# Retention phase: order of the TensorE waits around the feed-forward up projection, and order of ScalarE's y evacuation against the q high-part copy

A Trainium2 kernel in raw Bass, reviewed for correctness before it was run.

## The reference

~~~python
import numpy as np
import jax
import jax.numpy as jnp
def _softmax(x, axis=-1):
    return jax.nn.softmax(x, axis=axis)
def _gelu(x):
    return jax.nn.gelu(x, approximate=True)
def _silu(x):
    return jax.nn.silu(x)
def _sigmoid(x):
    return jax.nn.sigmoid(x)
def _layernorm(x, axis=-1, eps=1e-05):
    m = jnp.mean(x, axis=axis, keepdims=True)
    v = jnp.var(x, axis=axis, keepdims=True)
    return (x - m) / jnp.sqrt(v + eps)
def _scatter_add(tgt, idx, src, axis=0):
    return tgt.at[idx].add(src)
def _segment_sum(src, seg, n):
    return jax.ops.segment_sum(src, seg, n)
kernel_name = 'mk_recurrent_d1_jaxref_r8_5cf872'
def setup_inputs(seed: int=0):
    np.random.seed(seed)
    _w = jnp.asarray
    def _L0_attn_setup():
        import jax, jax.numpy as jnp
        import numpy as np
        NHEADS = 16
        SCALE_BASE = 64
        GN_EPS = 1e-05
        def rotate_every_two(x):
            x1 = x[..., ::2]
            x2 = x[..., 1::2]
            return jnp.stack((-x2, x1), axis=-1).reshape(x.shape)
        def xpos_apply(x, downscale, offset=0):
            B, T, C = x.shape
            half = C // 2
            scale_vec = (jnp.arange(0, C, 2, dtype=jnp.float32) + 0.4 * C) / (1.4 * C)
            min_pos = -(T + offset) // 2
            max_pos = T + offset + min_pos
            power = jnp.arange(min_pos, max_pos, dtype=jnp.float32) / SCALE_BASE
            scale = scale_vec[None, :] ** power[:, None]
            L = scale.shape[0]
            inv_freq = 1.0 / 10000.0 ** (jnp.arange(half, dtype=jnp.float32) / half)
            sinusoid = jnp.arange(L, dtype=jnp.float32)[:, None] * inv_freq[None, :]
            sin, cos = (jnp.sin(sinusoid), jnp.cos(sinusoid))
            if L > T:
                scale, sin, cos = (scale[-T:], sin[-T:], cos[-T:])
            if downscale:
                scale = 1.0 / scale
            sin = jnp.repeat(sin * scale, 2, axis=-1)
            cos = jnp.repeat(cos * scale, 2, axis=-1)
            return x * cos + rotate_every_two(x) * sin
        def decay_mask(nheads, T):
            gamma = 1.0 - 2.0 ** (-5.0 - jnp.arange(nheads, dtype=jnp.float32))
            idx = jnp.arange(T)
            diff = idx[:, None] - idx[None, :]
            keep = diff >= 0
            m = gamma[:, None, None] ** jnp.where(keep, diff, 0).astype(jnp.float32)
            return jnp.where(keep[None, :, :], m, 0.0)
        key = jax.random.key(seed)
        ks = jax.random.split(key, 6)
        B, T, C = (2, 256, 128)
        w_std = 0.02
        return {'x': jax.random.normal(ks[0], (B, T, C), jnp.float32), 'w_qkvff': jax.random.normal(ks[1], (5 * C, C), jnp.float32) * w_std, 'w_gated': jax.random.normal(ks[2], (C, C), jnp.float32) * w_std, 'b_gated': jnp.zeros((C,), jnp.float32), 'w_proj': jax.random.normal(ks[3], (C, C), jnp.float32) * w_std, 'b_proj': jnp.zeros((C,), jnp.float32), 'gn_w': jnp.ones((C,), jnp.float32), 'gn_b': jnp.zeros((C,), jnp.float32), 'w_ff': jax.random.normal(ks[4], (C, 2 * C), jnp.float32) * w_std, 'rms_w': jnp.ones((C,), jnp.float32)}
    _L0_attn_in = _L0_attn_setup()
    def _L0_ffn_setup():
        import jax, jax.numpy as jnp
        import numpy as np
        TOP_K = 4
        N_GROUP = 4
        TOPK_GROUP = 2
        ROUTED_SCALING = 2.5
        def _route(x, gate_weight):
            scores = jax.nn.sigmoid(x @ gate_weight.T)
            T, E = scores.shape
            gs = E // N_GROUP
            top2, _ = jax.lax.top_k(scores.reshape(T, N_GROUP, gs), 2)
            group_scores = top2.sum(-1)
            _, gidx = jax.lax.top_k(group_scores, TOPK_GROUP)
            gmask = jax.nn.one_hot(gidx, N_GROUP, dtype=jnp.float32).sum(1)
            smask = jnp.repeat(gmask, gs, axis=1) > 0.5
            masked = jnp.where(smask, scores, 0.0)
            topk_idx = jax.lax.top_k(masked, TOP_K)[1]
            topk_w = jnp.take_along_axis(scores, topk_idx, axis=1)
            topk_w = topk_w / (topk_w.sum(-1, keepdims=True) + 1e-20)
            topk_w = topk_w * ROUTED_SCALING
            combine = jnp.zeros((T, E), jnp.float32).at[jnp.arange(T)[:, None], topk_idx].add(topk_w)
            return combine
        key = jax.random.key(seed)
        ks = jax.random.split(key, 6)
        B, S, H = (2, 128, 128)
        E, I, Is = (16, 64, 256)
        g = lambda k, shape, scale: jax.random.normal(k, shape, dtype=jnp.float32) * scale
        return {'hidden_states': g(ks[0], (B, S, H), 1.0), 'gate_weight': g(ks[1], (E, H), 0.02), 'expert_up': g(ks[2], (E, H, I), 0.02), 'expert_down': g(ks[3], (E, I, H), 0.02), 'shared_up': g(ks[4], (H, Is), 0.02), 'shared_down': g(ks[5], (Is, H), 0.02)}
    _L0_ffn_in = _L0_ffn_setup()
    _d = {'L0_attn_x': _L0_attn_in['x'], 'L0_attn_w_qkvff': _L0_attn_in['w_qkvff'], 'L0_attn_w_gated': _L0_attn_in['w_gated'], 'L0_attn_b_gated': _L0_attn_in['b_gated'], 'L0_attn_w_proj': _L0_attn_in['w_proj'], 'L0_attn_b_proj': _L0_attn_in['b_proj'], 'L0_attn_gn_w': _L0_attn_in['gn_w'], 'L0_attn_gn_b': _L0_attn_in['gn_b'], 'L0_attn_w_ff': _L0_attn_in['w_ff'], 'L0_attn_rms_w': _L0_attn_in['rms_w'], 'L0_ffn_gate_weight': _L0_ffn_in['gate_weight'], 'L0_ffn_expert_up': _L0_ffn_in['expert_up'], 'L0_ffn_expert_down': _L0_ffn_in['expert_down'], 'L0_ffn_shared_up': _L0_ffn_in['shared_up'], 'L0_ffn_shared_down': _L0_ffn_in['shared_down']}
    _x0 = _d['L0_attn_x']
    _d['L0_attn_x'] = jax.random.normal(jax.random.fold_in(jax.random.key(seed), 1), (16, 512, 128), dtype=_x0.dtype)
    del _x0
    return _d
def reference(L0_attn_x, L0_attn_w_qkvff, L0_attn_w_gated, L0_attn_b_gated, L0_attn_w_proj, L0_attn_b_proj, L0_attn_gn_w, L0_attn_gn_b, L0_attn_w_ff, L0_attn_rms_w, L0_ffn_gate_weight, L0_ffn_expert_up, L0_ffn_expert_down, L0_ffn_shared_up, L0_ffn_shared_down):
    def _L0_attn_ref(x, w_qkvff, w_gated, b_gated, w_proj, b_proj, gn_w, gn_b, w_ff, rms_w):
        import jax, jax.numpy as jnp
        import numpy as np
        NHEADS = 16
        SCALE_BASE = 64
        GN_EPS = 1e-05
        def rotate_every_two(x):
            x1 = x[..., ::2]
            x2 = x[..., 1::2]
            return jnp.stack((-x2, x1), axis=-1).reshape(x.shape)
        def xpos_apply(x, downscale, offset=0):
            B, T, C = x.shape
            half = C // 2
            scale_vec = (jnp.arange(0, C, 2, dtype=jnp.float32) + 0.4 * C) / (1.4 * C)
            min_pos = -(T + offset) // 2
            max_pos = T + offset + min_pos
            power = jnp.arange(min_pos, max_pos, dtype=jnp.float32) / SCALE_BASE
            scale = scale_vec[None, :] ** power[:, None]
            L = scale.shape[0]
            inv_freq = 1.0 / 10000.0 ** (jnp.arange(half, dtype=jnp.float32) / half)
            sinusoid = jnp.arange(L, dtype=jnp.float32)[:, None] * inv_freq[None, :]
            sin, cos = (jnp.sin(sinusoid), jnp.cos(sinusoid))
            if L > T:
                scale, sin, cos = (scale[-T:], sin[-T:], cos[-T:])
            if downscale:
                scale = 1.0 / scale
            sin = jnp.repeat(sin * scale, 2, axis=-1)
            cos = jnp.repeat(cos * scale, 2, axis=-1)
            return x * cos + rotate_every_two(x) * sin
        def decay_mask(nheads, T):
            gamma = 1.0 - 2.0 ** (-5.0 - jnp.arange(nheads, dtype=jnp.float32))
            idx = jnp.arange(T)
            diff = idx[:, None] - idx[None, :]
            keep = diff >= 0
            m = gamma[:, None, None] ** jnp.where(keep, diff, 0).astype(jnp.float32)
            return jnp.where(keep[None, :, :], m, 0.0)
        B, T, C = x.shape
        H = NHEADS
        hd = C // H
        nrm = jnp.sqrt(jnp.sum(x * x, axis=-1, keepdims=True)) * C ** (-0.5)
        x_ = x / jnp.maximum(nrm, 1e-08) * rms_w
        qkvff = jnp.einsum('btc,oc->bto', x_, w_qkvff)
        q, k, v, ff = jnp.split(qkvff, [C, 2 * C, 3 * C], axis=-1)
        q = xpos_apply(q, downscale=False)
        k = xpos_apply(k, downscale=True)
        q = q.reshape(B, T, H, hd).transpose(0, 2, 1, 3)
        k = k.reshape(B, T, H, hd).transpose(0, 2, 1, 3)
        v = v.reshape(B, T, H, hd).transpose(0, 2, 1, 3)
        scores = jnp.einsum('bhtd,bhsd->bhts', q, k) * hd ** (-0.5)
        scores = scores * decay_mask(H, T)[None]
        y = jnp.einsum('bhts,bhsd->bhtd', scores, v)
        yg = y.transpose(0, 2, 1, 3).reshape(B * T, H, hd)
        mu = jnp.mean(yg, axis=-1, keepdims=True)
        var = jnp.mean((yg - mu) ** 2, axis=-1, keepdims=True)
        yg = (yg - mu) / jnp.sqrt(var + GN_EPS)
        y = yg.reshape(B * T, C) * gn_w + gn_b
        y = y.reshape(B, T, C)
        y = jax.nn.silu(jnp.einsum('btc,oc->bto', x, w_gated) + b_gated) * y
        y = jnp.einsum('btc,oc->bto', y, w_proj) + b_proj
        ff_out = jnp.einsum('bte,ce->btc', jax.nn.gelu(ff, approximate=False), w_ff)
        return x + ff_out + y
    def _L0_ffn_ref(hidden_states, gate_weight, expert_up, expert_down, shared_up, shared_down):
        import jax, jax.numpy as jnp
        import numpy as np
        TOP_K = 4
        N_GROUP = 4
        TOPK_GROUP = 2
        ROUTED_SCALING = 2.5
        def _route(x, gate_weight):
            scores = jax.nn.sigmoid(x @ gate_weight.T)
            T, E = scores.shape
            gs = E // N_GROUP
            top2, _ = jax.lax.top_k(scores.reshape(T, N_GROUP, gs), 2)
            group_scores = top2.sum(-1)
            _, gidx = jax.lax.top_k(group_scores, TOPK_GROUP)
            gmask = jax.nn.one_hot(gidx, N_GROUP, dtype=jnp.float32).sum(1)
            smask = jnp.repeat(gmask, gs, axis=1) > 0.5
            masked = jnp.where(smask, scores, 0.0)
            topk_idx = jax.lax.top_k(masked, TOP_K)[1]
            topk_w = jnp.take_along_axis(scores, topk_idx, axis=1)
            topk_w = topk_w / (topk_w.sum(-1, keepdims=True) + 1e-20)
            topk_w = topk_w * ROUTED_SCALING
            combine = jnp.zeros((T, E), jnp.float32).at[jnp.arange(T)[:, None], topk_idx].add(topk_w)
            return combine
        B, S, H = hidden_states.shape
        x = hidden_states.reshape(-1, H)
        combine = _route(x.astype(jnp.float32), gate_weight)
        up = jnp.einsum('th,ehi->eti', x, expert_up)
        down = jnp.einsum('eti,eih->eth', jax.nn.silu(up), expert_down)
        moe_out = jnp.einsum('te,eth->th', combine, down)
        shared = jax.nn.silu(x @ shared_up) @ shared_down
        return (moe_out + shared).reshape(B, S, H)
    x = L0_attn_x
    xn = _layernorm(x, axis=-1)
    s = _L0_attn_ref(xn, L0_attn_w_qkvff, L0_attn_w_gated, L0_attn_b_gated, L0_attn_w_proj, L0_attn_b_proj, L0_attn_gn_w, L0_attn_gn_b, L0_attn_w_ff, L0_attn_rms_w)
    g = _silu(_L0_ffn_ref(xn, L0_ffn_gate_weight, L0_ffn_expert_up, L0_ffn_expert_down, L0_ffn_shared_up, L0_ffn_shared_down))
    x = x + s * g
    return x
_drawn_inputs = setup_inputs
def setup_inputs(seed=0):
    import zlib
    import numpy as np
    out = dict(_drawn_inputs(seed))
    spreads = {'L0_attn_b_gated': (0.0, 0.8),
     'L0_attn_b_proj': (0.0, 0.8),
     'L0_attn_gn_w': (1.0, 0.6),
     'L0_attn_gn_b': (0.0, 0.8),
     'L0_attn_rms_w': (1.0, 0.6)}
    factors = {'L0_attn_w_qkvff': 8.0,
     'L0_attn_w_gated': 8.0,
     'L0_attn_w_proj': 8.0,
     'L0_attn_w_ff': 8.0,
     'L0_ffn_gate_weight': 5.645,
     'L0_ffn_expert_up': 4.934,
     'L0_ffn_expert_down': 4.9,
     'L0_ffn_shared_up': 3.088,
     'L0_ffn_shared_down': 3.035}
    for name, (base, spread) in spreads.items():
        noise = np.random.default_rng([zlib.crc32(name.encode()), seed]).standard_normal(out[name].shape)
        drawn = base * np.exp(spread * noise) if base else spread * noise
        out[name] = jnp.asarray(drawn.astype(out[name].dtype))
    for name, factor in factors.items():
        out[name] = (out[name] * factor).astype(out[name].dtype)
    return out
~~~

## The kernel before

This version passed the check below.

Parts that the change does not touch are left out, as marked.

~~~python
from contextlib import ExitStack
import numpy as np
import concourse.bass as bass
from concourse import mybir
P = 128
ALU = mybir.AluOpType
ACT = mybir.ActivationFunctionType
AX = mybir.AxisListType.X
F32 = mybir.dt.float32
F32R = mybir.dt.float32r
F16 = mybir.dt.float16
I32 = mybir.dt.int32
HEADS = 16
HD = 8
GROUPS = 4
CHUNK = 32
T = 512
CHUNKS = T // CHUNK
TILES = T // P
LN_EPS = 1e-5
GN_EPS = 1e-5
EXPERTS = 16
TOP_K = 4
TOPK_GROUP = 2
N_GROUP = 4
ROUTED_SCALING = 2.5
Q, QS, K, KS, V, FF, GATED, SHARED, MOE = 0, 1, 2, 3, 4, 5, 7, 8, 10
N_UP = 18
RMS_BLOCKS = 7
D_MOE, D_SHARED, D_FF, D_PROJ = 0, 8, 10, 12
N_DOWN = 13
N_SPLIT = 10
SCRATCH = 15
XPARTS = 4
PARTS = ((0, 0), (0, 1), (1, 0))
ROUTE_STEPS = 15
FILLER, MARK = -1.0, -3.0
def shape_tables():
    C = P
# ... lines 40 to 42 left out
    inv_freq = 1.0 / 10000.0 ** (np.arange(C // 2) / (C // 2))
    angle = t[None, :] * inv_freq[ch // 2][:, None]
    sign = np.where(ch % 2 == 0, -1.0, 1.0)[:, None]
    gamma = 1.0 - 2.0 ** (-5.0 - ch // HD)
    local = np.arange(T) % CHUNK
    base = gamma * scale_vec[ch // 2] ** (1 / 64.0)
    grow = base[:, None] ** (local[None, :] + 1.0)
    cos, sin = np.cos(angle), np.sin(angle) * sign
    rope = np.stack([cos * grow * HD ** -0.5, sin * grow * HD ** -0.5, cos / grow, sin / grow], 1)
    in_group = (ch // HD) % 4
    decay = base ** CHUNK
    col = np.arange(32)
    same_head = in_group[:, None] == (col // HD)[None, :]
    state_mask = same_head * decay[:, None]
    carry = np.repeat(np.repeat(decay[:, None], 32, 1)[:, :, None], CHUNKS, 2)
    carry[:, :, 0] = 0.0
    causal = (ch % CHUNK)[:, None] <= np.arange(CHUNK)[None, :]
    head_of = in_group[:, None] == np.arange(4)[None, :]
    router = np.zeros((P, 8, P))
    for m in range(8):
# ... lines 63 to 71 left out
def wait(engine, semaphore, value):
    if not isinstance(value, int) or value > 0:
        engine.wait_ge(semaphore, value)
class Shared:
    pass
def build(nc, x, w_up, w_down, w_gate, vecs, t_rope, t_state, t_carry, t_causal, t_head,
          t_router, t_ident, out):
    rows = x.shape[0]
    NB = rows // T
    NT = rows // P
    g = Shared()
    with ExitStack() as ctx, ExitStack() as early:
        def sb(name, shape, dt=F32):
            return ctx.enter_context(nc.sbuf_tensor(name, shape, dt))
        def sb_early(name, shape, dt=F32):
            return early.enter_context(nc.sbuf_tensor(name, shape, dt))
        def sem(name):
            return ctx.enter_context(nc.semaphore(name))
# ... lines 90 to 113 left out
        g.banks = ctx.enter_context(nc.psum_tensor("banks", [P, 8, T], F32))
# ... lines 115 to 148 left out
        with nc.Block() as block:
# ... lines 150 to 180 left out
            def _(dve):
# ... lines 182 to 195 left out
                dve.wait_ge(s_up_raw, 32)
                nc.vector.tensor_scalar(up_raw[:, 0:RMS_BLOCKS * P], up_raw[:, 0:RMS_BLOCKS * P], vec[:, 0:1], None,
                                        ALU.mult).then_inc(s_rms_fold, 1)
                dve.wait_ge(s_rms_fold, 1)
# ... lines 200 to 205 left out
                step(nc.vector.tensor_reduce(v_mean, v_w, AX, ALU.add))
                step(nc.vector.tensor_scalar(v_mean, v_mean, 1.0 / HD, None, ALU.mult))
                nc.vector.tensor_tensor(v_w, v_w, v_mean.unsqueeze(2).broadcast_to([P, HEADS, HD]),
                                        ALU.subtract).then_inc(s_fold, 1)
                statistics(1)
                dve.wait_ge(s_amax_all, 1)
                step(nc.vector.tensor_scalar(power, amax_all, 2.0 ** -60, None, ALU.max))
                step(nc.vector.tensor_scalar(power.bitcast(I32), power.bitcast(I32), 0x7F800000, None, ALU.bitwise_and))
                step(nc.vector.reciprocal(inverse, power))
                nc.vector.tensor_tensor(both, power[:, 0:1], power[:, 1:2], ALU.mult).then_inc(s_step, 1)
                steps[0] += 1
                nc.vector.tensor_scalar(up_raw[:, Q * P:K * P], up_raw[:, Q * P:K * P], inverse[:, 0:1], None, ALU.mult)
                nc.vector.tensor_scalar(up_raw[:, K * P:V * P], up_raw[:, K * P:V * P], inverse[:, 1:2], None,
                                        ALU.mult).then_inc(s_fold, 1)
                dve.wait_ge(s_ctab, 32)
                dve.wait_ge(s_step, steps[0])
                nc.vector.tensor_scalar(causal[:, :], causal[:, :], both, None, ALU.mult).then_inc(s_tab_scaled, 1)
                nc.vector.tensor_scalar(state_mask[:, :], state_mask[:, :], both, None, ALU.mult).then_inc(s_tab_scaled, 1)
                statistics(2)
                dve.wait_ge(s_hi, 1)
# ... lines 226 to 233 left out
                step(nc.vector.tensor_tensor(var_eps, b[:, :, 2], b[:, :, 5], ALU.add))
                nc.vector.tensor_scalar(row_mean[:, :], mean_sum, 0.5, None, ALU.mult).then_inc(s_step, 1)
                steps[0] += 1
                step(nc.vector.scalar_tensor_tensor(mean_gap, mean_gap, 0.25, mean_gap, ALU.mult, ALU.mult))
                nc.vector.scalar_tensor_tensor(var, var_eps, 1.0 / P, mean_gap, ALU.mult, ALU.add).then_inc(s_var, 1)
                dve.wait_ge(s_var, 1)
                nc.vector.tensor_scalar(var_eps, var, LN_EPS, None, ALU.add).then_inc(s_var, 1)
                dve.wait_ge(s_hi, 2)
                nc.vector.tensor_tensor(down[1][:, :], down_raw, down[0][:, :].bitcast(F32), ALU.subtract).then_inc(s_split, 1)
# ... lines 243 to 246 left out
                step(nc.vector.tensor_tensor(nrm, two_std[:, NT:2 * NT], row_rstd[:, :], ALU.mult))
                step(nc.vector.tensor_scalar(nrm, nrm, 1e-8, None, ALU.max))
                step(nc.vector.reciprocal(row_rms[:, :], nrm))
                dve.wait_ge(s_tab_scaled, 2)
# ... lines 251 to 253 left out
def attend(nc, sem, g):
    with ExitStack() as ctx:
        attend_in(nc, sem, g, lambda name, shape, dt=F32: ctx.enter_context(nc.sbuf_tensor(name, shape, dt)))
def attend_in(nc, sem, g, sb):
    NB, banks, up, down = g.NB, g.banks, g.up, g.down_whole
    xn_all, y_all, skip_all, comb_all, y_var = g.xn_all, g.y_all, g.skip_all, g.comb_all, g.y_var
    ident, rope, vec, vexp = g.ident, g.rope, g.vec, g.vexp
    def part(at, count=1):
        return g.scratch[:, at * T:(at + count) * T]
    xn, xn_t = part(0), part(1)
    ff = part(2, 2)
    cosine, sine = part(4), part(5)
    q_t, k_t = part(6), part(7)
    k_rows, v_rows = part(8), part(9)
    probs = part(10, 4)
    u_in = xs = y_sq = part(14)
    states = sb("states", [P, T])[:, :]
    xs_t = [sb("xs_t_hi", [P, T], F32R)[:, :], sb("xs_t_lo", [P, T], F32R)[:, :]]
    q_16 = sb("q_16", [P, 2, T], F16)
    k_16 = sb("k_16", [P, 2, T], F16)
    k_heads = sb("k_heads", [P, 2, 4 * T], F16)
    SLOTS = EXPERTS + 4
    score = sb("score", [P, TILES * EXPERTS])[:, :]
    pairs = sb("pairs", [P, TILES * N_GROUP, 6])
    sums = sb("sums", [P, TILES, N_GROUP + 6])
    group_marked = sb("group_marked", [P, TILES, N_GROUP + 6])
    small = sb("small", [P, 3, TILES])
    kept = sb("kept", [P, TILES, SLOTS])
    marked = sb("marked", [P, TILES, SLOTS])
    largest = sb("largest", [P, TILES, 8])
    s_norm = sem("a_rows_normed")
    s_norm_s = sem("a_rows_rms_normed")
    s_tr = sem("a_transposed")
    s_xnt = sem("a_xn_t_ready")
    s_xst = sem("a_xs_t_ready")
    s_keep = sem("a_xn_t_kept")
    s_gate = sem("a_logits_ready")
    s_score = sem("a_gate_scores_ready")
    s_route = sem("a_route_step")
    s_filled = sem("a_fillers_set")
    s_ffup = sem("a_ff_up_done")
    s_gelu = sem("a_gelu_ready")
    s_ffdn = sem("a_ff_down_done")
    s_skip = sem("a_skip_kept")
    s_kp = sem("a_k_projected")
    s_kr = sem("a_k_rotated")
    s_kt = sem("a_k_t_ready")
    s_kp16 = sem("a_k_parts")
    s_kl16 = sem("a_k_low_part")
    s_kh = sem("a_k_heads_ready")
    s_qp = sem("a_q_projected")
    s_qr = sem("a_q_rotated")
    s_qt = sem("a_q_t_ready")
    s_qp16 = sem("a_q_high_part")
    s_ql16 = sem("a_q_low_part")
    s_vp = sem("a_v_projected")
    s_vr = sem("a_v_rows_ready")
    s_vx = sem("a_v_expanded")
    s_ktr = sem("a_k_transposed")
    s_krow = sem("a_k_rows_ready")
    s_u = sem("a_updates_done")
    s_um = sem("a_updates_masked")
    s_st = sem("a_states_ready")
    s_sc = sem("a_scores_done")
    s_p = sem("a_probs_ready")
    s_y = sem("a_y_done")
    s_yk = sem("a_y_kept")
    s_yv = sem("a_y_variances")
    s_split, s_weights, s_tables, s_zero = g.s_split, g.s_weights, g.s_tables, g.s_zero
    def split_matmul(out, block, rhs, start=True):
        for i, (a, c) in enumerate(PARTS):
            last = nc.tensor.matmul(out, up[a][:, block * P:(block + 1) * P], rhs[c],
                                    start=start and i == 0, stop=i == 2)
        return last
    with nc.Block() as block:
        @block.sync
        def _(sp):
            with sp.Fori(0, NB) as b:
                wait(sp, s_xnt, b + 1)
                wait(sp, s_norm, b + 1)
                sp.dma_start(xn_all[:, bass.ds(b * T, T)], xn_t).then_inc(s_keep, 16)
            sp.wait_ge(s_keep, 16 * NB)
        @block.tensor
        def _(pe):
            pe.wait_ge(s_split, 3)
            pe.wait_ge(s_weights, 32)
            pe.wait_ge(s_tables, 48)
            def transposes(b):
                wait(pe, s_norm, b + 1)
                wait(pe, s_qr, 2 * b)
                for j in range(TILES):
                    nc.tensor.transpose(banks[:, 4, j * P:(j + 1) * P], xn[:, j * P:(j + 1) * P], ident[:, :])
                wait(pe, s_norm_s, b + 1)
                for j in range(TILES):
                    last = nc.tensor.transpose(banks[:, 5, j * P:(j + 1) * P], xs[:, j * P:(j + 1) * P], ident[:, :])
                last.then_inc(s_tr, 1)
            def feed_forward_up(b):
                wait(pe, s_xst, 2 * b + 2)
                wait(pe, s_krow, b)
                wait(pe, s_vr, b)
                for k in range(2):
                    split_matmul(banks[:, 6 + k, :], FF + k, xs_t).then_inc(s_ffup, 1)
            def project_k(b):
                wait(pe, s_xnt, b + 1)
                split_matmul(banks[:, 4, :], K, xs_t)
                split_matmul(banks[:, 5, :], KS, xs_t).then_inc(s_kp, 1)
            def feed_forward_down(b):
                for k in range(2):
                    last = nc.tensor.matmul(banks[:, 6, :], down[:, k * P:(k + 1) * P],
                                            ff[:, k * T:(k + 1) * T], start=k == 0, stop=k == 1)
                last.then_inc(s_ffdn, 1)
            def gate(b):
                wait(pe, s_gelu, 2 * b + 2)
                for j in range(TILES):
                    last = nc.tensor.matmul(banks[:, 7, j * EXPERTS:(j + 1) * EXPERTS], xn_t[:, j * P:(j + 1) * P],
                                            g.gate_w[:, :], start=True, stop=True)
                last.then_inc(s_gate, 1)
            def project_q(b):
                wait(pe, s_kr, 2 * b + 2)
                split_matmul(banks[:, 4, :], Q, xs_t)
                split_matmul(banks[:, 5, :], QS, xs_t).then_inc(s_qp, 1)
            def project_v(b):
                wait(pe, s_score, b + 1)
                for j in range(TILES):
                    for i, (a, c) in enumerate(PARTS):
                        last = nc.tensor.matmul(banks[:, 7, j * P:(j + 1) * P], xs_t[a][:, j * P:(j + 1) * P],
                                                up[c][:, V * P:(V + 1) * P], start=i == 0, stop=i == 2)
                last.then_inc(s_vp, 1)
            def k_by_rows(b):
                wait(pe, s_kt, b + 1)
                wait(pe, s_skip, b + 1)
                for j in range(TILES):
                    last = nc.tensor.transpose(banks[:, 6, j * P:(j + 1) * P], k_t[:, j * P:(j + 1) * P], ident[:, :])
                last.then_inc(s_ktr, 1)
            def wait_for_state_updates(b):
                wait(pe, s_krow, b + 1)
                wait(pe, s_vr, b + 1)
                wait(pe, s_yk, 2 * b)
            def state_updates(b):
                for j in range(TILES):
                    for c in range(4):
                        for h in range(GROUPS):
                            rows = slice(32 * c, 32 * c + 32)
                            cols = slice(j * P + 32 * h, j * P + 32 * h + 32)
                            last = nc.tensor.matmul(banks[32 * h:32 * h + 32, c, 32 * j:32 * j + 32],
                                                    k_rows[rows, cols], v_rows[rows, cols], start=True, stop=True)
                last.then_inc(s_u, 1)
            def scores(b, groups):
                wait(pe, s_kh, b + 1)
                wait(pe, s_qp16, b + 1)
                wait(pe, s_ql16, b + 1)
                wait(pe, s_um, b + 1)
                for h in groups:
                    for n in range(CHUNKS):
                        rows, cols = slice(32 * h, 32 * h + 32), slice(CHUNK * n, CHUNK * n + CHUNK)
                        for i, (a, c) in enumerate(PARTS):
                            last = nc.tensor.matmul(banks[:, h, cols], k_heads[rows, a, n * P:(n + 1) * P],
                                                    q_16[rows, c, cols], start=i == 0, stop=i == 2)
                    last.then_inc(s_sc, 1)
            def outputs_of_chunks(b, groups):
                wait(pe, s_st, b + 1)
                wait(pe, s_vx, b + 1)
                for h in groups:
                    wait(pe, s_p, 4 * b + h + 1)
                    for n in range(CHUNKS):
                        j, c = n // 4, n % 4
                        nc.tensor.matmul(banks[32 * c:32 * c + 32, h, 32 * j:32 * j + 32],
                                         probs[:, h * T + CHUNK * n:h * T + CHUNK * n + CHUNK],
                                         vexp[:, n * P + 32 * h:n * P + 32 * h + 32],
                                         start=j == 0, stop=n == 0, skip_group_check=True)
            def outputs_of_states(b):
                st = states.rearrange("p (e n) -> p e n", n=CHUNKS)
                for n in range(1, CHUNKS):
                    j, c = n // 4, n % 4
                    for h in range(GROUPS):
                        rows = slice(32 * h, 32 * h + 32)
                        last = nc.tensor.matmul(banks[32 * c:32 * c + 32, h, 32 * j:32 * j + 32],
                                                q_t[rows, CHUNK * n:CHUNK * n + CHUNK], st[rows, :, n - 1],
                                                start=False, stop=True, skip_group_check=True)
                last.then_inc(s_y, 1)
            transposes(0)
            feed_forward_up(0)
            project_k(0)
            gate(0)
            feed_forward_down(0)
            project_q(0)
            project_v(0)
            k_by_rows(0)
            transposes(1)
            def body(b, last=False):
                wait_for_state_updates(b)
                feed_forward_up(b + 1)
                state_updates(b)
                project_k(b + 1)
                scores(b, (0, 1))
                gate(b + 1)
                scores(b, (2,))
                feed_forward_down(b + 1)
                scores(b, (3,))
                outputs_of_chunks(b, (0, 1))
                project_q(b + 1)
                outputs_of_chunks(b, (2, 3))
                project_v(b + 1)
                if not last:
                    transposes(b + 2)
                k_by_rows(b + 1)
                outputs_of_states(b)
            body(0)
            with pe.Fori(1, NB - 2) as b:
                body(b)
            body(NB - 2, True)
            wait_for_state_updates(NB - 1)
            nc.tensor.transpose(banks[:, 5, 0:P], xn[:, 0:P], ident[:, :])
            state_updates(NB - 1)
            scores(NB - 1, range(GROUPS))
            outputs_of_chunks(NB - 1, range(GROUPS))
            outputs_of_states(NB - 1)
        @block.scalar
        def _(act):
            vx = vexp[:, :].rearrange("p (j c g h e) -> p j c g h e", j=TILES, c=4, g=GROUPS, h=4)
            vr = v_rows.rearrange("p (j g h e) -> p j g h e", j=TILES, g=GROUPS, h=4)
            def norm_s(b):
                wait(act, s_norm, b + 1)
                wait(act, s_tr, b)
                wait(act, s_st, b - 1)
                for j in range(TILES):
                    last = nc.scalar.activation(xs[:, j * P:(j + 1) * P], xn[:, j * P:(j + 1) * P], ACT.Copy,
                                                scale=g.row_rms[:, bass.ds(b * TILES + j, 1)])
                last.then_inc(s_norm_s, 1)
            def x_by_channels(b):
                wait(act, s_tr, b + 1)
                wait(act, s_keep, b * 16)
                wait(act, s_gate, b)
                wait(act, s_skip, b)
                wait(act, s_vp, b)
                nc.scalar.copy(xs_t[0], banks[:, 5, :]).then_inc(s_xst, 1)
                nc.scalar.copy(xn_t, banks[:, 4, :]).then_inc(s_xnt, 1)
            def gelu(b):
                wait(act, s_ffdn, b)
                for k in range(2):
                    wait(act, s_ffup, 2 * b + k + 1)
                    nc.scalar.activation(ff[:, k * T:(k + 1) * T], banks[:, 6 + k, :], ACT.Gelu).then_inc(s_gelu, 1)
            def gate_scores(b):
                wait(act, s_gate, b + 1)
                wait(act, s_route, b * ROUTE_STEPS)
                nc.scalar.activation(score, banks[:, 7, 0:TILES * EXPERTS], ACT.Sigmoid).then_inc(s_score, 1)
            def high_part_k(b):
                wait(act, s_kt, b + 1)
                wait(act, s_kh, b)
                nc.scalar.copy(k_16[:, 0, :], k_t).then_inc(s_kp16, 1)
            def high_part_q(b):
                wait(act, s_qt, b + 1)
                wait(act, s_sc, 4 * b)
                nc.scalar.copy(q_16[:, 0, :], q_t).then_inc(s_qp16, 1)
            def rows_of_v(b):
                wait(act, s_vp, b + 1)
                wait(act, s_u, b)
                nc.scalar.copy(v_rows, banks[:, 7, :]).then_inc(s_vr, 1)
            def rows_of_k(b):
                wait(act, s_ktr, b + 1)
                wait(act, s_u, b)
                nc.scalar.copy(k_rows, banks[:, 6, :]).then_inc(s_krow, 1)
            def expand_v(b):
                wait(act, s_vr, b + 1)
                wait(act, s_y, b)
                for h in range(4):
                    for c in range(4):
                        last = nc.scalar.copy(vx[32 * h:32 * h + 32, :, c, :, h, :], vr[32 * c:32 * c + 32, :, :, h, :])
                last.then_inc(s_vx, 1)
            def keep_y(b, last=False):
                wait(act, s_y, b + 1)
                y_b = banks[:, 0:4, 0:P].rearrange("p g (j e) -> p j g e", j=TILES)
                nc.scalar.copy(y_all[:, bass.ds(b * T, T)].rearrange("p (j g e) -> p j g e", j=TILES, g=GROUPS),
                               y_b).then_inc(s_yk, 1)
                wait(act, s_tr, NB if last else b + 3)
                nc.scalar.activation(y_sq.rearrange("p (j g e) -> p j g e", j=TILES, g=GROUPS),
                                     y_b, ACT.Square).then_inc(s_yk, 1)
            act.wait_ge(s_zero, 1)
            norm_s(0)
            x_by_channels(0)
            gelu(0)
            gate_scores(0)
            high_part_k(0)
            high_part_q(0)
            rows_of_v(0)
            rows_of_k(0)
            norm_s(1)
            x_by_channels(1)
            def body(b, last=False):
                expand_v(b)
                gelu(b + 1)
                gate_scores(b + 1)
                high_part_k(b + 1)
                if not last:
                    norm_s(b + 2)
                rows_of_v(b + 1)
                if not last:
                    x_by_channels(b + 2)
                rows_of_k(b + 1)
                high_part_q(b + 1)
                keep_y(b, last)
            body(0)
            with act.Fori(1, NB - 2) as b:
                body(b)
            body(NB - 2, True)
            expand_v(NB - 1)
            keep_y(NB - 1, True)
        @block.vector
        def _(dve):
            row_mean, row_rstd = g.row_mean, g.row_rstd
            def norm_rows(b):
                wait(dve, s_tr, b)
                for j in range(TILES):
                    tile = xn_all[:, bass.ds(b * T + j * P, P)]
                    mean = row_mean[:, bass.ds(b * TILES + j, 1)]
                    last = nc.vector.tensor_scalar(xn[:, j * P:(j + 1) * P], tile, mean,
                                                   row_rstd[:, bass.ds(b * TILES + j, 1)], ALU.subtract, ALU.mult)
                last.then_inc(s_norm, 1)
            def split_x(b):
                wait(dve, s_xst, 2 * b + 1)
                nc.vector.tensor_tensor(xs_t[1], banks[:, 5, :], xs_t[0].bitcast(F32), ALU.subtract).then_inc(s_xst, 1)
            def rotate(b, s_projected, s_rotated, at):
                wait(dve, s_projected, b + 1)
                if at == 0:
                    wait(dve, s_kt, b + 1)
                else:
                    wait(dve, s_qt, b)
                nc.vector.tensor_tensor(cosine, banks[:, 4, :], rope[:, at, :], ALU.mult).then_inc(s_rotated, 1)
                nc.vector.tensor_tensor(sine, banks[:, 5, :], rope[:, at + 1, :], ALU.mult).then_inc(s_rotated, 1)
            def expand_k(b):
                wait(dve, s_kp16, b + 1)
                wait(dve, s_kl16, b + 1)
                wait(dve, s_sc, 4 * b)
                heads = k_heads[:, :, :].rearrange("p w (n h s) -> p (w n) h s", h=4, s=CHUNK)
                k_chunks = k_16[:, :, :].rearrange("p w (n s) -> p (w n) s", s=CHUNK)
                for h in range(4):
                    last = nc.vector.tensor_scalar(heads[:, :, h, :], k_chunks, g.head_of[:, h:h + 1], None, ALU.mult)
                last.then_inc(s_kh, 1)
            def keep_skip(b):
                wait(dve, s_ffdn, b + 1)
                wait(dve, s_xnt, b + 1)
                nc.vector.scalar_tensor_tensor(skip_all[:, bass.ds(b * T, T)], banks[:, 6, :], vec[:, 4:5], xn_t,
                                               ALU.add, ALU.add).then_inc(s_skip, 1)
            def carry_states(b):
                wait(dve, s_u, b + 1)
                wait(dve, s_st, b)
                wait(dve, s_yv, b)
                nc.vector.tensor_tensor(u_in.rearrange("p (e j c) -> p j c e", e=32, j=TILES),
                                        banks[:, 0:4, 0:P].rearrange("p c (j e) -> p j c e", j=TILES),
                                        g.state_mask[:, :].unsqueeze(1).unsqueeze(1).broadcast_to([P, TILES, 4, 32]),
                                        ALU.mult).then_inc(s_um, 1)
                wait(dve, s_um, b + 1)
                wait(dve, s_y, b)
                nc.vector.tensor_tensor_scan(states, g.carry[:, :], u_in, 0.0, ALU.mult, ALU.add).then_inc(s_st, 1)
            def mask_scores(b, groups):
                for h in groups:
                    wait(dve, s_sc, 4 * b + h + 1)
                    wait(dve, s_y, b)
                    nc.vector.tensor_tensor(probs[:, h * T:(h + 1) * T].rearrange("p (n t) -> p n t", t=CHUNK),
                                            banks[:, h, :].rearrange("p (n t) -> p n t", t=CHUNK),
                                            g.causal[:, :].unsqueeze(1).broadcast_to([P, CHUNKS, CHUNK]),
                                            ALU.mult).then_inc(s_p, 1)
            def variances(b):
                wait(dve, s_yk, 2 * b + 2)
                nc.vector.tensor_reduce(y_var[:, bass.ds(b * (TILES * HEADS), TILES * HEADS)],
                                        y_sq.rearrange("p (h e) -> p h e", e=HD), AX, ALU.add).then_inc(s_yv, 1)
            def choose_experts(b, steps, part):
                def step(instruction):
                    instruction.then_inc(s_route, 1)
                    steps[0] += 1
                    dve.wait_ge(s_route, b * ROUTE_STEPS + steps[0])
                total, inverse, tiny = (small[:, i, :] for i in range(3))
                def mark(values, marked, width, count):
                    nc.vector.memset(tiny, 1e-20)
                    for j in range(TILES):
                        last = nc.vector.max(largest[:, j, :], values[:, j, 0:width])
                    step(last)
                    step(nc.vector.memset(largest[:, :, count:8], FILLER))
                    nc.vector.memset(tiny, 1e-20)
                    for j in range(TILES):
                        last = nc.vector.match_replace(marked[:, j, :], largest[:, j, :], values[:, j, :], MARK)
                    step(last)
                if part == 0:
                    wait(dve, s_score, b + 1)
                    s4 = score.rearrange("p (g e) -> p g e", e=4)
                    nc.vector.tensor_tensor(pairs[:, :, 0:3], s4[:, :, 0:3], s4[:, :, 1:4], ALU.add)
                    nc.vector.tensor_tensor(pairs[:, :, 3:5], s4[:, :, 0:2], s4[:, :, 2:4], ALU.add)
                    step(nc.vector.tensor_tensor(pairs[:, :, 5:6], s4[:, :, 0:1], s4[:, :, 3:4], ALU.add))
                    step(nc.vector.tensor_reduce(sums[:, :, 0:N_GROUP],
                                                 pairs[:, :, :].rearrange("p (t g) e -> p t g e", g=N_GROUP), AX, ALU.max))
                    mark(sums, group_marked, 8, TOPK_GROUP)
                    step(nc.vector.tensor_scalar(sums[:, :, 0:N_GROUP], group_marked[:, :, 0:N_GROUP],
                                                 MARK / 2 + FILLER / 2, None, ALU.is_lt))
                    step(nc.vector.tensor_tensor(kept[:, :, 0:EXPERTS].rearrange("p t (g e) -> p t g e", e=4),
                                                 score.rearrange("p (t g e) -> p t g e", g=N_GROUP, e=4),
# ... lines 649 to 678 left out
            def body(b, last=False):
# ... lines 680 to 682 left out
                rotate(b + 1, s_kp, s_kr, 2)
                if not last:
                    norm_rows(b + 2)
                mask_scores(b, (2,))
# ... lines 687 to 690 left out
                expand_k(b + 1)
                if not last:
                    split_x(b + 2)
                choose_experts(b + 1, steps, 1)
# ... lines 695 to 725 left out
def combine(nc, sem, g):
    with ExitStack() as ctx:
        combine_in(nc, sem, g, lambda name, shape, dt=F32: ctx.enter_context(nc.sbuf_tensor(name, shape, dt)))
def combine_in(nc, sem, g, sb):
# ... lines 730 to 744 left out
    N_MOE, N_SH = 8, 2
    N_BLK = N_MOE + N_SH
    U, B, O, G, YT, CT = 0, 2, 4, 5, 6, 7
# ... lines 748 to 774 left out
    s_out = sem("c_out_stored")
    def sequences(engine, body, end=None):
        body(0, True)
        body(1, False)
        with engine.Fori(2, NB) as b:
            body(b, False)
        if end is not None:
            end(NB - 1)
    with nc.Block() as block:
        @block.sync
        def _(sp):
            def body(b, first):
                if not first:
                    wait(sp, s_res, b)
                sp.dma_start(x_in.rearrange("p (j c) -> p j c", c=P), x_rows[:, bass.ds(b * TILES, TILES), :]
# ... lines 790 to 792 left out
        def _(pool):
# ... lines 794 to 802 left out
            def body(b, first):
# ... lines 804 to 806 left out
                wait(pool, s_yt, b + 1)
                if not first:
                    wait(pool, s_pr, b)
                nc.gpsimd.tensor_tensor(y_gated, gated, y_t, ALU.mult).then_inc(s_yg, 1)
                for k in range(2, N_BLK):
                    low_part(b, k)
                    if k == 5 and not first:
                        store(b - 1)
            sequences(pool, body, store)
            pool.wait_ge(s_out, 16 * NB)
        @block.tensor
        def _(pe):
            pe.wait_ge(s_zero, 1)
            def by_rows(b):
# ... lines 821 to 823 left out
                last.then_inc(s_bt, 1)
            def split_matmul(out, block, rhs):
                for i, (a, c) in enumerate(PARTS):
                    last = nc.tensor.matmul(out, up[a][:, block * P:(block + 1) * P], rhs[c], start=i == 0, stop=i == 2)
                return last
            def block_up(b, k):
                wait(pe, s_silu, b * N_BLK + k - 1)
                split_matmul(banks[:, U + k % 2, :], SHARED + k, x_t).then_inc(s_up, 1)
            def spread(b, first, m):
                if not (first and m < 2):
                    wait(pe, s_h, b * N_MOE + m - 1)
                nc.tensor.matmul(banks[:, B + m % 2, :], router[:, m * P:(m + 1) * P], comb_t,
# ... lines 836 to 846 left out
            def body(b, first):
                wait(pe, s_xhi, b + 1)
                wait(pe, s_xlo, b + 1)
                block_up(b, 0)
                if not first:
                    block_down(b - 1, N_BLK - 2)
                block_up(b, 1)
                wait(pe, s_cp, 2 * b + 2)
                if not first:
                    wait(pe, s_res, b - 1)
                for j in range(TILES):
                    last = nc.tensor.transpose(banks[0:2 * EXPERTS, CT, j * P:(j + 1) * P],
                                               comb_parts[:, j * 2 * EXPERTS:(j + 1) * 2 * EXPERTS], ident[:, :])
                last.then_inc(s_ct, 1)
                if not first:
                    last_blocks(b - 1)
                    wait(pe, s_tot, b)
                split_matmul(banks[:, G, :], GATED, x_t).then_inc(s_gp, 1)
                block_up(b, 2)
                wait(pe, s_ctr, b + 1)
                spread(b, first, 0)
                wait(pe, s_yn, b + 1)
                if not first:
                    wait(pe, s_yt, b)
                for j in range(TILES):
# ... lines 872 to 874 left out
                spread(b, first, 1)
                if not first:
                    wait(pe, s_g, b)
                block_down(b, 0)
                if not first:
                    by_rows(b - 1)
                for k in range(4, N_BLK):
# ... lines 882 to 895 left out
        def _(act):
            nc.scalar.activation(y_std[:, :], y_std[:, :], ACT.Sqrt, bias=g.eps[:, 0:1], scale=1.0 / HD).then_inc(s_std, 1)
            def block_silu(b, first, k):
# ... lines 899 to 902 left out
                else:
                    m = k - N_SH
                    if not (first and m < 2):
                        wait(act, s_h, b * N_MOE + m - 1)
                    nc.scalar.activation(act_out[m % 2], banks[:, U + k % 2, :], ACT.Silu).then_inc(s_silu, 1)
# ... lines 908 to 918 left out
            def body(b, first):
                wait(act, s_up, b * N_BLK)
                wait(act, s_gp, b)
                nc.scalar.copy(x_t[0], xn_all[:, bass.ds(b * T, T)]).then_inc(s_xhi, 1)
                if not first:
                    high_part(b - 1, N_BLK - 1)
                block_silu(b, first, 0)
# ... lines 926 to 930 left out
                high_part(b, 1)
                if not first:
                    silu_of_sum(b - 1)
                wait(act, s_gp, b + 1)
# ... lines 935 to 947 left out
        def _(dve):
# ... lines 949 to 961 left out
            def body(b, first):
# ... lines 963 to 975 left out
                nc.vector.tensor_tensor(yn.rearrange("p (h e) -> p h e", e=HD),
                                        y_all[:, bass.ds(b * T, T)].rearrange("p (h e) -> p h e", e=HD),
                                        y_rstd.unsqueeze(2).broadcast_to([P, TILES * HEADS, HD]), ALU.mult).then_inc(s_yn, 1)
                if not first:
                    multiply(b - 1)
                for m in range(N_MOE):
# ... lines 982 to 985 left out
                    nc.vector.tensor_tensor(hidden[k % 2], act_out[m % 2], banks[:, B + m % 2, :],
                                            ALU.mult).then_inc(s_h, 1)
                    if m == 2 and not first:
                        residual(b - 1)
                    if m == 6:
# ... lines 991 to 998 left out
def kernel(**inputs):
# ... lines 1000 to 1004 left out
    C = 128
# ... lines 1006 to 1018 left out
    args = [nc.dram_tensor(k, v.shape, _mybir.dt.from_np(v.dtype), kind="ExternalInput").ap() for k, v in arrays.items()]
    out = nc.dram_tensor("out", arrays["x"].shape, _mybir.dt.from_np(_np.dtype("float32")), kind="ExternalOutput").ap()
# ... lines 1021 to 1024 left out
~~~

## The change

The change shortens the stall between one sequence and the next in the attention loop. TensorE now starts the first half of the next sequence's feed-forward up projection, in bank 6, before it waits for y of the previous sequence to leave banks 0 to 3; the second half still follows that wait. ScalarE evacuates and squares y as soon as the outputs are done, and makes the fp16 high part of the next q afterwards. The arithmetic stays the same.

~~~diff
--- before.py
+++ after.py
@@ -346,14 +346,16 @@
                 wait(pe, s_norm_s, b + 1)
                 for j in range(TILES):
                     last = nc.tensor.transpose(banks[:, 5, j * P:(j + 1) * P], xs[:, j * P:(j + 1) * P], ident[:, :])
                 last.then_inc(s_tr, 1)
-            def feed_forward_up(b):
+            def feed_forward_up(b, updated=None):
                 wait(pe, s_xst, 2 * b + 2)
                 wait(pe, s_krow, b)
                 wait(pe, s_vr, b)
-                for k in range(2):
-                    split_matmul(banks[:, 6 + k, :], FF + k, xs_t).then_inc(s_ffup, 1)
+                split_matmul(banks[:, 6, :], FF, xs_t).then_inc(s_ffup, 1)
+                if updated is not None:
+                    wait_for_state_updates(updated)
+                split_matmul(banks[:, 7, :], FF + 1, xs_t).then_inc(s_ffup, 1)
             def project_k(b):
                 wait(pe, s_xnt, b + 1)
                 split_matmul(banks[:, 4, :], K, xs_t)
                 split_matmul(banks[:, 5, :], KS, xs_t).then_inc(s_kp, 1)
@@ -440,10 +442,9 @@
             project_v(0)
             k_by_rows(0)
             transposes(1)
             def body(b, last=False):
-                wait_for_state_updates(b)
-                feed_forward_up(b + 1)
+                feed_forward_up(b + 1, b)
                 state_updates(b)
                 project_k(b + 1)
                 scores(b, (0, 1))
                 gate(b + 1)
@@ -549,10 +550,10 @@
                 rows_of_v(b + 1)
                 if not last:
                     x_by_channels(b + 2)
                 rows_of_k(b + 1)
+                keep_y(b, last)
                 high_part_q(b + 1)
-                keep_y(b, last)
             body(0)
             with act.Fori(1, NB - 2) as b:
                 body(b)
             body(NB - 2, True)
~~~

## The check

The check is the build for the chip, then a run in the instruction-level simulator with its race detector on. The run must end, and the outputs must be finite and agree with the reference within bounds. The ways it can end:

A. it passes
B. a data race: two accesses to the same memory (SBUF, PSUM or DRAM) that nothing orders, a PSUM bank conflict among them
C. a semaphore race: a wait that different increments can meet, or an increment or clear that is not ordered with a wait and can change what the wait sees
D. deadlock or hang: instructions wait on each other for ever, whether the build finds the cycle, the simulator stops, or the run times out
E. NaN or inf turns up in an output or on the way
F. wrong values: finite, but they differ from the reference by more than the check allows
G. a read of memory that was never written or still holds another tile's data, or an access out of bounds
H. the build refuses the kernel: no space, an operand or instruction that the hardware rules do not allow, or a check of the builder such as low-precision accumulation
I. the chip stops the program with an error

## The review, before the run

Two orderings are relaxed: the first `FF` matmul against `s_yk`, and `keep_y(b)` against `high_part_q(b+1)`.

**Bank 6, the place that moved.** `split_matmul(banks[:, 6, :], FF, xs_t)` for b+1 now precedes `wait(pe, s_yk, 2 * b)`.
- The last reader of bank 6 is `rows_of_k(b)`, which raises `s_krow` to b+1. `feed_forward_up(b+1)` still waits for that through `wait(pe, s_krow, b)`.
- The earlier reader, `keep_skip(b)`, is covered because `k_by_rows(b)` waited for `s_skip` b+1.
- The operands `xs_t` are guarded by `s_xst` at 2(b+1)+2.
- `s_yk` protects only banks 0 to 3. ScalarE reading those while TensorE writes bank 6 is no bank conflict.

**Bank 7.** Its reader `rows_of_v(b)` is ordered by `s_vr` b+1, awaited at the top.

**Banks 0 to 3.** `state_updates(b)` still comes after `wait_for_state_updates(b)`. `keep_y(b-1)` has raised `s_yk` to 2b only when both its copy and its Square are done. A full-array matmul still stands between that wait and the tiled matmuls, as the transpose does in the tail.

**Counts.**
- `s_ffup` still rises twice per sequence, bank 6 first, as `gelu` expects with 2b+k+1.
- At b=0 the `s_yk` value is the int 0 and `wait` skips it.
- `updated=0` passes `is not None`. The prologue's `feed_forward_up(0)` passes nothing.
- `wait_for_state_updates` is defined later in the function but before the first call, so the closure resolves.
- The register form inside `Fori` is the old expression. The repeated `s_krow` and `s_vr` waits are harmless.

**Deadlock on ScalarE.**
- `keep_y(b)` waits for `s_y` b+1 and `s_tr` b+3. In TensorE's `body(b)`, `transposes(b+2)` precedes `outputs_of_states(b)`, so the second follows from the first. In the last trip the value is NB, already reached.
- The question is whether `s_y` b+1 can need `high_part_q(b+1)`. That copy waits for `s_qt` b+2, a rewrite of the single `q_t` buffer. `outputs_of_states(b)` reads `q_t`, so in a version free of races the rewrite already follows `s_y` b+1. `keep_y` therefore never waits on anything behind the q copy.
- `scores(b)` needs `s_qp16` b+1, which is issued in trip b-1 after `keep_y(b-1)`. That one needs only TensorE's trip b-1. There is no cycle.

**Scratch part 14 (`u_in = xs = y_sq`).** The earlier Square writes it after three events:
- The scan has read `u_in`: `s_st`, then TensorE's wait, then `s_y`.
- `transposes(b+2)` has read `xs`: `s_tr`.
- `variances(b-1)` has read the old squares: `s_yv` is awaited in `carry_states(b)`.

`carry_states(b+1)` still waits for `s_yv` b+1. None of this used the `s_qt` wait that formerly came first.

**`q_t` and `q_16` after the later copy.**
- `s_yk` no longer implies `s_qp16`, so a hidden user could have leaned on it. TensorE does not: `scores` waits for `s_qp16` and `s_ql16` itself.
- The next rewrite of `q_t` must follow `outputs_of_states(b+1)`, which follows `scores(b+1)` and so the copy.
- Overwriting `q_16[:, 0]` is guarded by `s_sc` at 4(b+1).

**Least trusted place.** The code that makes `q_t` and the low part of q lies in omitted lines. If the low part were ordered only through `s_yk`, it would now race. The dedicated semaphores `s_qp16` and `s_ql16` make that improbable.

**Other points.** Shapes, dtypes, initialisation and numerics are untouched. No buffer, semaphore or instruction kind is added, so the build has nothing new to refuse.

Chances: A 95%, B 2%, C 0.5%, D 1.5%, E 0.2%, F 0.4%, G 0.2%, H 0.1%, I 0.1%.

Forecast: A

## The result

The version failed with a data race.

~~~text
PsumBankConflict: PSUM bank conflict (core 0): PE WRITE(banks) and the earlier DVE READ(banks) both use PSUM bank 5, partitions 0-31, and nothing orders them: the earlier instruction is DVE instruction #932 and engine PE is only synchronized with DVE instructions through #930. Two engines may not access one 2048-byte PSUM bank within the same 32-partition quadrant at the same time, reads included and whether or not their bytes overlap (here partitions 0-127 on DVE and 0-127 on PE): the bank is one single-ported RAM per partition and the hardware does not arbitrate. On trn2 the NEFF runs to completion and NRT reports TRAINIUM_NC_ERROR_TYPE_PSUM_COLLISION (NRT_EXEC_COMPLETED_WITH_ERR, code 1004), a colliding read can return corrupted data and a colliding Activation or DVE write is mostly dropped; measured for every pairing of a PE write, an Activation read or write and a DVE read or write in one block, clean across quadrants and across banks. Order the two with a semaphore wait, or put them on different banks. (neuron-cc's scheduler fences such pairs, in a pass concourse does not run; Tile serializes the accesses to each PSUM bank.)
Prior Instruction I-3232 : DVE TensorTensor out=[dt.float32@scratch_set+2560:[[7680, 128], [1, 512]]] in=[dt.float32@banks_set+2560:[[4096, 128], [1, 512]], dt.float32@rope_set+512:[[2048, 128], [1, 512]]] op=AluOpType.mult  update:S[a_q_rotated]++1
Current Instruction I-2114 :  PE Matmult wait:S[a_y_kept]>=30 out=[dt.float32@banks_set+2560:[[4096, 128], [1, 128]]] in=[dt.float32@ident_set:[[128, 128], [1, 128]], dt.float32@scratch_set:[[7680, 128], [1, 128]]] start_tensor_calc=True stop_tensor_calc=True is_transpose=True tile_size=(128, 128) tile_position=(0, 0) 
~~~

## The repair

A later version passed the same check. Against the failing version:

~~~diff
--- before.py
+++ after.py
@@ -341,45 +341,46 @@
             def transposes(b):
                 wait(pe, s_norm, b + 1)
                 wait(pe, s_qr, 2 * b)
                 for j in range(TILES):
                     nc.tensor.transpose(banks[:, 4, j * P:(j + 1) * P], xn[:, j * P:(j + 1) * P], ident[:, :])
                 wait(pe, s_norm_s, b + 1)
                 for j in range(TILES):
                     last = nc.tensor.transpose(banks[:, 5, j * P:(j + 1) * P], xs[:, j * P:(j + 1) * P], ident[:, :])
                 last.then_inc(s_tr, 1)
-            def feed_forward_up(b, updated=None):
+            def feed_forward_up(b, k):
                 wait(pe, s_xst, 2 * b + 2)
                 wait(pe, s_krow, b)
                 wait(pe, s_vr, b)
-                split_matmul(banks[:, 6, :], FF, xs_t).then_inc(s_ffup, 1)
-                if updated is not None:
-                    wait_for_state_updates(updated)
-                split_matmul(banks[:, 7, :], FF + 1, xs_t).then_inc(s_ffup, 1)
-            def project_k(b):
-                wait(pe, s_xnt, b + 1)
-                split_matmul(banks[:, 4, :], K, xs_t)
-                split_matmul(banks[:, 5, :], KS, xs_t).then_inc(s_kp, 1)
+                split_matmul(banks[:, 6 + k, :], FF + k, xs_t).then_inc(s_ffup, 1)
+            def project_k(b, swapped):
+                if not swapped:
+                    wait(pe, s_xnt, b + 1)
+                    split_matmul(banks[:, 4, :], K, xs_t)
+                else:
+                    split_matmul(banks[:, 5, :], KS, xs_t).then_inc(s_kp, 1)
             def feed_forward_down(b):
                 for k in range(2):
                     last = nc.tensor.matmul(banks[:, 6, :], down[:, k * P:(k + 1) * P],
                                             ff[:, k * T:(k + 1) * T], start=k == 0, stop=k == 1)
                 last.then_inc(s_ffdn, 1)
             def gate(b):
                 wait(pe, s_gelu, 2 * b + 2)
                 for j in range(TILES):
                     last = nc.tensor.matmul(banks[:, 7, j * EXPERTS:(j + 1) * EXPERTS], xn_t[:, j * P:(j + 1) * P],
                                             g.gate_w[:, :], start=True, stop=True)
                 last.then_inc(s_gate, 1)
-            def project_q(b):
-                wait(pe, s_kr, 2 * b + 2)
-                split_matmul(banks[:, 4, :], Q, xs_t)
-                split_matmul(banks[:, 5, :], QS, xs_t).then_inc(s_qp, 1)
+            def project_q(b, swapped):
+                if not swapped:
+                    wait(pe, s_kr, 2 * b + 2)
+                    split_matmul(banks[:, 4, :], Q, xs_t)
+                else:
+                    split_matmul(banks[:, 5, :], QS, xs_t).then_inc(s_qp, 1)
             def project_v(b):
                 wait(pe, s_score, b + 1)
                 for j in range(TILES):
                     for i, (a, c) in enumerate(PARTS):
                         last = nc.tensor.matmul(banks[:, 7, j * P:(j + 1) * P], xs_t[a][:, j * P:(j + 1) * P],
                                                 up[c][:, V * P:(V + 1) * P], start=i == 0, stop=i == 2)
                 last.then_inc(s_vp, 1)
             def k_by_rows(b):
                 wait(pe, s_kt, b + 1)
@@ -417,64 +418,74 @@
                 wait(pe, s_vx, b + 1)
                 for h in groups:
                     wait(pe, s_p, 4 * b + h + 1)
                     for n in range(CHUNKS):
                         j, c = n // 4, n % 4
                         nc.tensor.matmul(banks[32 * c:32 * c + 32, h, 32 * j:32 * j + 32],
                                          probs[:, h * T + CHUNK * n:h * T + CHUNK * n + CHUNK],
                                          vexp[:, n * P + 32 * h:n * P + 32 * h + 32],
                                          start=j == 0, stop=n == 0, skip_group_check=True)
-            def outputs_of_states(b):
+            def outputs_of_states(b, groups):
                 st = states.rearrange("p (e n) -> p e n", n=CHUNKS)
                 for n in range(1, CHUNKS):
                     j, c = n // 4, n % 4
-                    for h in range(GROUPS):
+                    for h in groups:
                         rows = slice(32 * h, 32 * h + 32)
                         last = nc.tensor.matmul(banks[32 * c:32 * c + 32, h, 32 * j:32 * j + 32],
                                                 q_t[rows, CHUNK * n:CHUNK * n + CHUNK], st[rows, :, n - 1],
                                                 start=False, stop=True, skip_group_check=True)
-                last.then_inc(s_y, 1)
+                return last
             transposes(0)
-            feed_forward_up(0)
-            project_k(0)
+            feed_forward_up(0, 0)
+            feed_forward_up(0, 1)
+            project_k(0, False)
+            project_k(0, True)
             gate(0)
             feed_forward_down(0)
-            project_q(0)
+            project_q(0, False)
+            project_q(0, True)
             project_v(0)
             k_by_rows(0)
             transposes(1)
             def body(b, last=False):
-                feed_forward_up(b + 1, b)
+                wait_for_state_updates(b)
+                feed_forward_up(b + 1, 0)
                 state_updates(b)
-                project_k(b + 1)
-                scores(b, (0, 1))
+                feed_forward_up(b + 1, 1)
+                project_k(b + 1, False)
+                scores(b, (0,))
+                project_k(b + 1, True)
+                scores(b, (1,))
                 gate(b + 1)
                 scores(b, (2,))
                 feed_forward_down(b + 1)
                 scores(b, (3,))
                 outputs_of_chunks(b, (0, 1))
-                project_q(b + 1)
+                project_q(b + 1, False)
+                outputs_of_states(b, (0, 1))
+                project_q(b + 1, True)
                 outputs_of_chunks(b, (2, 3))
                 project_v(b + 1)
+                outputs_of_states(b, (2, 3)).then_inc(s_y, 1)
                 if not last:
                     transposes(b + 2)
                 k_by_rows(b + 1)
-                outputs_of_states(b)
             body(0)
             with pe.Fori(1, NB - 2) as b:
                 body(b)
             body(NB - 2, True)
             wait_for_state_updates(NB - 1)
+            pe.wait_ge(s_qr, 2 * NB)
             nc.tensor.transpose(banks[:, 5, 0:P], xn[:, 0:P], ident[:, :])
             state_updates(NB - 1)
             scores(NB - 1, range(GROUPS))
             outputs_of_chunks(NB - 1, range(GROUPS))
-            outputs_of_states(NB - 1)
+            outputs_of_states(NB - 1, range(GROUPS)).then_inc(s_y, 1)
         @block.scalar
         def _(act):
             vx = vexp[:, :].rearrange("p (j c g h e) -> p j c g h e", j=TILES, c=4, g=GROUPS, h=4)
             vr = v_rows.rearrange("p (j g h e) -> p j g h e", j=TILES, g=GROUPS, h=4)
             def norm_s(b):
                 wait(act, s_norm, b + 1)
                 wait(act, s_tr, b)
                 wait(act, s_st, b - 1)
                 for j in range(TILES):
~~~

## Why

**Which instructions collide.** The PE instruction writes `banks_set+2560` from `scratch_set` offset 0 and `ident_set`. That is bank 5, `xn` and `ident`, 128 columns. Its wait is `S[a_y_kept]>=30`. With x of (16, 512, 128), NB is 16, and 30 is `2 * b` at b = NB-1 = 15. `body(NB - 2, True)` waits only for 28. So this is the lone transpose in the tail: `nc.tensor.transpose(banks[:, 5, 0:P], xn[:, 0:P], ident[:, :])`.

The DVE instruction writes scratch part 5 (`sine`) from bank 5 and `rope_set+512`, which is table 1, and it raises `a_q_rotated`. That is the sine line of `rotate` with `at` = 0. The sequence is 15, the last whose QS projection goes into bank 5; `project_q(15)` runs in TensorE's `body(14)`.

**Why nothing orders them.** In trips 0 to 13, `transposes(b + 2)` is the next writer of bank 5. Its `wait(pe, s_qr, 2 * b)`, called with b+2, covers the rotation of sequence b+1. `body(NB - 2, True)` skips that call, and the tail transpose has no `s_qr` wait of its own. It has only `wait_for_state_updates(NB - 1)`: `s_krow`, `s_vr` and `s_yk`.

Before the change `s_yk` was enough. ScalarE ran `high_part_q(15)` before `keep_y(14)`. `high_part_q(15)` waits for `s_qt` 16, which is raised once q_t of sequence 15 has been formed from cosine and sine. So `s_yk` at 30 implied that DVE had read bank 5. The swap puts `keep_y(b, last)` first, so `s_yk` reaches 30 without any word about the q rotation. The message agrees: PE is synchronized with DVE through #930, and the reader is #932.

The other hunk, the first half of the feed-forward moved before the wait, plays no part in this pair. The tail does not call `feed_forward_up`.

**The repair.** The line that removes the fault is `pe.wait_ge(s_qr, 2 * NB)` before the tail transpose. `rotate` raises the semaphore twice per sequence, so 16 sequences give 32, and 32 is reached only when the last sine read has completed. It cures the race, since it orders the very read the tool names. The projection that this rotation needs, `project_q(15)`, stands earlier in TensorE's program, and the later version that holds this wait ran to its end. No printed hunk touches the order of `keep_y` and `high_part_q`, so the swap stays in.

The rest does not order this pair: splitting `feed_forward_up`, `project_k`, `project_q` and `outputs_of_states`, putting the `s_yk` wait back in front of the bank 6 matmul, and raising `s_y` earlier. The last trip still skips `transposes`, and none of those lines waits for the q rotation.

**Not settled.** The passing version contains all these edits together. The one wait alone on the failing version is not run, nor is either hunk of the change alone. The lines that form `q_t` and raise `s_qt` are left out above. That they follow the sine product is inferred from the data flow and from the earlier version passing.

## On a chip

Harm is possible: the page "PSUM — Partial Sum Buffer" of the Trainium skill says that a TensorE write overlapping a VectorE read of one bank and quadrant raises `PSUM_COLLISION` (status 1004), and that colliding readers mostly get wrong data. By the code, a transpose that came first would also overwrite 128 columns of the QS projection before q of the last sequence was formed from it. Whether the two would meet in time on a chip is not shown.

## The review in hindsight

The step that went wrong is "`s_yk` protects only banks 0 to 3." Its conclusion about bank 6 holds, and banks 0 to 3 are what `keep_y` reads, but a semaphore also vouches for everything its engine waited for earlier in program order. Before the change that included `s_qt`, and through it the reads of bank 5 by `rotate`.

The review came close. It wrote that "`s_yk` no longer implies `s_qp16`, so a hidden user could have leaned on it", and in that passage followed only the copy's output `q_16` and, on the q_t side, only the next rewrite. It did not follow the copy's wait back through `s_qt` to what DVE had read to make q_t.

It also mentioned the tail transpose, as the full-array matmul that stands "between that wait and the tiled matmuls", without asking which bank it writes. The printed line says `banks[:, 5, 0:P]`. Asking who last read bank 5 leads to `rotate`. Asking what orders the two leads to `transposes`, whose `s_qr` wait is skipped under `if not last`. The definitions of `rotate` and `transposes`, the `if not last` and the tail transpose are all printed.

The place named as least trusted was the omitted q_t and low-part code, not the tail. B was given 2%.

## What to carry to other kernels

When a step that raises a semaphore moves ahead of another step on the same engine, list every wait that used to stand before the increment. Each such wait was passed on to everyone who waits for that semaphore, including users of buffers the moved step never touches.

Check the epilogue separately from the loop. A wait that sits inside a call skipped in the last trip is not made for that trip's count, so the epilogue cannot lean on it for the last trip's work, and even a matmul whose result is not needed is a PSUM write that must be ordered with the other engines' earlier accesses to that bank within the same 32-partition quadrant.
